# A change to a kernel

A Trainium2 kernel in raw Bass. Each change is traced through the code before it is run; then its result is given, and at the end why.

## The inputs

From the reference program:

~~~python
kernel_name = 'mk_flamingo_gated_d2_seqx_r8_46d15c'
~~~

The reference program's inputs, by name, type and shape:

~~~text
x: float32 [2, 256, 128]
ctx_1024: float32 [2, 512, 128]
mask_1x1xSxS2_bk0: bool [1, 1, 256, 512]
mask_BxSxS2_bk1: bool [2, 256, 512]
g_xattn: float32 [2]
g_ffn: float32 [2]
L0_xattn_Wq: float32 [128, 128]
L0_xattn_bq: float32 [128]
L0_xattn_Wk: float32 [128, 128]
L0_xattn_bk: float32 [128]
L0_xattn_Wv: float32 [128, 128]
L0_xattn_bv: float32 [128]
L0_xattn_Wo: float32 [128, 128]
L0_xattn_bo: float32 [128]
L0_ffn_weight: float32 [128, 128]
L1_xattn_W_Q: float32 [1024, 128]
L1_xattn_b_Q: float32 [1024]
L1_xattn_W_K: float32 [1024, 128]
L1_xattn_b_K: float32 [1024]
L1_xattn_W_V: float32 [1024, 128]
L1_xattn_b_V: float32 [1024]
L1_xattn_W_out: float32 [128, 1024]
L1_xattn_b_out: float32 [128]
L1_ffn_Wg: float32 [128, 32]
L1_ffn_W1: float32 [32, 128, 64]
L1_ffn_W2: float32 [32, 64, 128]
L1_ffn_W3: float32 [32, 128, 64]
L1_ffn_Ws1: float32 [128, 128]
L1_ffn_Ws2: float32 [128, 128]
L1_ffn_Ws3: float32 [128, 128]
~~~

## The kernel

This version passes the check below. Parts that the changes do not touch are left out, as marked.

~~~python
import concourse.bass as bass
from concourse import mybir
from contextlib import ExitStack
F32 = mybir.dt.float32
F32R = mybir.dt.float32r
BF16 = mybir.dt.bfloat16
U8 = mybir.dt.uint8
ALU = mybir.AluOpType
ACT = mybir.ActivationFunctionType
X = mybir.AxisListType.X
P = 128
B, SQ, SK = 2, 256, 512
TOK = B * SQ
NT = TOK // P
NC = B * SK // P
NQ = SQ // P
NK = SK // P
LN_EPS = 1e-5
COL, NCOLS = {}, 0
for _name, _n in (("bq0", 1), ("bk0", 1), ("bq00", 1), ("bk00", 1), ("bq1", 8), ("bk1", 8), ("gates", 4), ("lo_k", 1), ("lo_q", 1),
                  ("neg_half", 4), ("bv0", 1), ("bv1", 8)):
    COL[_name], NCOLS = slice(NCOLS, NCOLS + _n), NCOLS + _n
FAR = 1.7e38
EXPERTS, HID, TOP = 32, 64, 4
CAP = 4 * TOK * TOP // EXPERTS
PAIRS = EXPERTS // 2
HALVES = PAIRS + 1
LEAD = 6
NS, NP, NCOL = 3, 6, 8
NV = 4
NV1 = 3
NKQ = 3
class Block:
    def __init__(self, m, layer, b, g, first):
        self.m, self.layer, self.b, self.g, self.first = m, layer, b, g, first
        self.heads, self.width, self.depth = ((4, 32, 8), (2, 64, 64))[layer]
        self.groups = (4, 8)[layer]
# ... lines 38 to 46 stand in the diff
        for b in range(B):
            for g in range((4, 8)[layer]):
                blocks.append(Block(len(blocks), layer, b, g, first))
                first = blocks[-1].end
# ... lines 51 to 56 stand in the diff
LN01_AT = 6
Y_DONE = {(k.layer, k.b): k.out_at + 1 for k in BLOCKS if k.g == k.groups - 1}
LATE_JOBS = {"ln": 7, "logits": 8, "rank": 13, "turn_gate": 15}
LATE_ROUTER = {4: (0, 1), 6: (3,), 9: (6,), 10: (8, 9, 10), 13: (12,)}
HIDDEN_AT = {e: (e,) for e in range(2 * STEPS)}
HIDDEN_AT.update({STEPS: (), STEPS + 1: (STEPS,), STEPS + 2: (STEPS + 1,), STEPS + 3: (STEPS + 2, STEPS + 3)})
def make_plan():
    before = [("k", 0), ("kn", 0), ("ln", 0, 0), ("q", 0), ("qn", 0)]
# ... lines 65 to 71 stand in the diff
        for half in range(2):
# ... lines 73 to 78 stand in the diff
            plan.setdefault(Y_DONE[0, b] + o, []).append(job)
    after = {}
    for o, name in ((4, "ln"), (6, "logits"), (11, "rank"), (13, "turn_gate")):
        for b in range(B):
            job = (name, 3, b) if name == "ln" else (name, b)
            if b:
                after.setdefault(LATE_JOBS[name], []).append(job)
            else:
                plan.setdefault(Y_DONE[1, b] + o, []).append(job)
    order = before + [j for t in sorted(plan) for j in plan[t]] + [j for o in sorted(after) for j in after[o]]
    number = {j: n for n, j in enumerate(order)}
    last = [j for o in after for j in after[o]]
    place, count = {}, [0, 0]
    for j in order:
        i = 1 if j in last else number[j] % 2
# ... lines 94 to 96 left out
    for j in order:
        if j[0] in ("k", "q", "kn", "qn"):
            count += 1
# ... lines 100 to 112 stand in the diff
EXPERT_PIECES = (slice(0, 6), slice(6, 12), slice(12, HALVES))
PIECES_FROM = 14
VALUES_AT = {4: (0, (0, 1, 2, 3)), 20: (1, (0,)), 22: (1, (1,)), 29: (1, (2,)), 37: (1, (3,))}
def mixes(k):
    return k.b + 1 if k.layer == 0 else k.m - 5
# ... lines 118 to 121 left out
def unit(u):
    k = [k for k in BLOCKS if k.first <= u < k.end][0]
    return (k, *divmod(u - k.first, NQ))
def build(nc, a, out):
    ctx = ExitStack()
    with ctx:
        def sb(name, shape, dt=F32):
            return ctx.enter_context(nc.sbuf_tensor(name, shape, dt))
        def sem(name):
            return ctx.enter_context(nc.semaphore(name))
        bank = [ctx.enter_context(nc.psum_tensor(f"bank{i}", [P, 512], F32)) for i in range(8)]
        score_bank = bank[0:2]
        turn_bank = bank[2:4]
        mix_bank, y_bank = bank[4], bank[7]
# ... lines 136 to 143 left out
        bq0, bk0, bv0, bq1, bk1, bv1 = (cols[:, COL[n]] for n in ("bq0", "bk0", "bv0", "bq1", "bk1", "bv1"))
# ... lines 145 to 147 left out
        x_sb = sb("x_sb", [P, NT, P])
        xn = sb("xn", [P, NT, P])
# ... lines 150 to 152 left out
        stats = sb("stats", [P, NT, 6])
        mv = sb("mv", [P, NT, 2])
        veps = sb("veps", [P, NT])
        rstd = sb("rstd", [P, NT])
        tmp = sb("tmp", [P, NQ, P])
        masked = sb("masked", [P, NS, SK])
        probs = sb("probs", [P, NP, SK])
        neg_max = sb("neg_max", [P, NCOL])
        sums = sb("sums", [P, NCOL])
# ... lines 162 to 167 stand in the diff
        w00T = shared[:, 0:256].rearrange("p (i c) -> p i c", i=2)
        w0T = shared[:, 256:768].rearrange("p (i c) -> p i c", i=4)
        mask0 = shared[:, 768:1280].bitcast(BF16).rearrange("p (t k) -> p t k", t=NQ)
        ctxT = shared[:, 1280:2304]
        v_flat = shared[:, 2304:2816].rearrange("p (k c) -> p k c", k=NK)
# ... lines 173 to 179 left out
        bo0 = sb("bo0", [P, P])
# ... lines 181 to 194 left out
        q1 = sb("q1", [P, NKQ, 2, 2, SQ], F32R)
        q1_high, q1_both = q1[:, :, :, 0, :], q1[:, :, :, 1, :]
        small = sb("small", [P, 5 * P])
# ... lines 198 to 204 stand in the diff
        wg = sb("wg", [P, EXPERTS])
        we2 = sb("we2", [P, HALVES, P])
        m0_u8 = we2[:, 4:6, :].rearrange("p e c -> p (e c)").bitcast(U8).rearrange("p (t k) -> p t k", t=NQ)
        m1_u8 = we2[:, 0:4, :].rearrange("p e c -> p (e c)").bitcast(U8).rearrange("p (b t k) -> p b t k", b=B, t=NQ)
# ... lines 209 to 222 stand in the diff
        def w1_values(n, g):
            return (w1_early if g < 4 else w1_late)[:, g % 4:g % 4 + 2, n, 2, :]
        flat = probsT[:, :, :, :, :].rearrange("p a h k q -> p (a h k q)")
        silu = flat[:, 2048:3072].rearrange("p (i t) -> p i t", i=2)
        hidT = masked
# ... lines 228 to 234 left out
        homes = [t[:, c:c + 512] for t, begin, end in ((parts, 3072, 6144), (early, 0, 3072), (low_flat, 0, 1024), (query_flat, 0, 1024),
                                                       (parts, 0, 3072), (ctx_flat, 0, 2048)) for c in range(begin, end, 512)]
# ... lines 237 to 244 left out
        ld = {n: sem("ld_" + n) for n in (
            "x0", "x1", "ctx0", "ctx1", "cols", "ident", "had", "w00", "w0", "w0v", "bo0", "m0", "w1", "bo1", "m1", "fw", "wg", "moe0", "moe1", "moe2")}
        late_ready = sem("late_ready")
# ... lines 248 to 259 left out
        exped = sem("exped")
        recipped = sem("recipped")
        normed = sem("normed")
        turned = sem("turned")
# ... lines 264 to 269 stand in the diff
        half_done = sem("half_done")
        high_ready = sem("high_ready")
        split_step = sem("split_step")
# ... lines 273 to 276 left out
        val_ready = sem("val_ready")
# ... lines 278 to 315 left out
        def freed(job):
            return job_free[PLACE[job][0]], PLACE[job][1] + 1
# ... lines 318 to 322 left out
        def _(sp):
# ... lines 324 to 329 left out
            sp.dma_start(x_sb[:, NQ:NT, :], a["x"][:, NQ:NT, :]).then_inc(ld["x1"], 16)
# ... lines 331 to 375 left out
            own = [slice(64 * h, 64 * h + 64) for h in range(2)]
            def stack_k(k):
                i, s = k.m % 2, k.m % NKQ
                sp.wait_ge(*freed(("k", k.m)))
                sp.wait_ge(scored, BLOCKS[k.m - NKQ].end)
                for h in range(2):
                    sp.dma_start(k1_both[own[h], s, h, :].bitcast(F32), k1_low[own[h], i, :].bitcast(F32)).then_inc(k_stacked[s], 16)
                    sp.dma_start(k1_both[own[1 - h], s, h, :].bitcast(F32), k1_high[own[h], s, :].bitcast(F32)).then_inc(k_stacked[s], 16)
            def stack_q(k):
                i, s = k.m % 2, k.m % NKQ
                sp.wait_ge(*freed(("q", k.m)))
                sp.wait_ge(scored, BLOCKS[k.m - NKQ].end)
                for h in range(2):
                    sp.dma_start(q1[own[h], s, h, :, :].bitcast(F32),
                                 q1_split[own[h], i, 0, :].bitcast(F32).unsqueeze(1).to_broadcast([64, 2, SQ])).then_inc(q_stacked[s], 16)
                    sp.dma_start(q1_both[own[1 - h], s, h, :].bitcast(F32),
                                 q1_split[own[h], i, 1, :].bitcast(F32)).then_inc(q_stacked[s], 16)
            for t in sorted(PLAN):
                for j in PLAN[t]:
                    if j[0] in ("k", "q") and BLOCKS[j[1]].layer == 1:
                        (stack_k if j[0] == "k" else stack_q)(BLOCKS[j[1]])
                        n = j[1] - PIECES_FROM
                        if j[0] == "q" and 0 <= n < 9:
                            w, name, part = (we1, we3, we2)[n % 3], ("we1", "we3", "we2")[n % 3], EXPERT_PIECES[n // 3]
                            sp.wait_ge(projected_out, B)
# ... lines 401 to 416 left out
            sp.wait_ge(job_done, jobs_done(range(8)))
            for b in range(B):
                sp.wait_ge(*freed(("turn_gate", b)))
# ... lines 420 to 427 left out
        def _(pool):
            late = [0]
            def publish_late(ins):
                late[0] += 1
                ins.then_inc(late_ready, 1)
                pool.wait_ge(late_ready, late[0])
            def rstd_of(n, b):
# ... lines 435 to 438 left out
                if (n, b) in BY_POOL:
                    pool.wait_ge(rstd_ready, LN[n, b] + 1)
                    for i in ts:
# ... lines 442 to 448 stand in the diff
            def split(high, low, full, ready):
                splits[0] += 1
                pool.tensor_scalar(high, full, 1.0, 1.0, ALU.mult, ALU.mult).then_inc(split_step, 1)
                pool.wait_ge(split_step, splits[0])
                pool.tensor_tensor(low, full, high.bitcast(F32), ALU.subtract).then_inc(ready, 1)
            def split_part(what, n):
# ... lines 455 to 459 left out
                else:
                    pool.wait_ge(ld["w1"], 16)
                    if n == 4:
                        pool.wait_ge(scored, TOTAL // 2)
                    split(w1_part(0, n), w1_part(1, n), w1_full[:, n, :, :], w1_split)
            def split_weights(n):
                d, which = divmod(n, 3)
                pool.wait_ge(ld[f"moe{d // 3}"], 48)
                if n < 6:
                    pool.wait_ge(scored, TOTAL // 2)
                elif n < 12:
                    pool.wait_ge(job_done, jobs_done(range(4)))
# ... lines 472 to 474 left out
                else:
                    pool.wait_ge(job_done, jobs_done(range(8)))
# ... lines 477 to 488 left out
            publish_late(pool.memset(val[:, 0, :, :], 0.0))
            publish_late(pool.memset(q0[:, 0, :, :].bitcast(F32), 0.0))
            publish_late(pool.memset(q0[:, 1:4, :, :].bitcast(F32), 0.0))
# ... lines 492 to 495 left out
            pool.tensor_scalar(mask0[:, :, :], m0_u8[:, :, :], FAR, -FAR, ALU.mult, ALU.add).then_inc(mask_ready[0], 1)
            pool.wait_ge(fw_ready, 1)
            publish_late(pool.memset(val[:, 1:NV, :, :], 0.0))
            def values(b, g):
# ... lines 500 to 507 stand in the diff
                bo = (bo0, bo1)[layer]
                pool.tensor_scalar(bo[:, :], bo[:, :], tanh_g[:, layer:layer + 1], 1.0, ALU.mult, ALU.mult).then_inc(bias_scaled, 1)
            def add_bias(layer, b):
                pool.wait_ge(bias_scaled, layer + 1)
                pool.wait_ge(*normed_rows(2 * layer, b))
# ... lines 513 to 519 stand in the diff
                if t in (10, 43):
                    scale_bias(int(t > 10))
                for b in range(B):
                    if t == (13, 16)[b]:
                        add_bias(0, b)
                    if t == Y_DONE[0, b] + 14:
# ... lines 526 to 531 stand in the diff
                    split_part(*SPLIT_AT[t])
                if t in WEIGHTS_AT:
                    split_weights(WEIGHTS_AT[t])
                if t == LN01_AT + 1:
# ... lines 536 to 542 left out
                    rstd_of(3, 0)
                if t >= 12 and t % 2 == 0 and t < 12 + 2 * B * NQ:
                    pool.wait_ge(ld["m1"], 16)
                    b, i = divmod((t - 12) // 2, NQ)
# ... lines 547 to 553 stand in the diff
                                                    fill=0.0, base=0, pattern=[[1, P]], channel_multiplier=-1))
            for e in range(2 * STEPS):
                for n in WEIGHTS_LATER.get(e, ()):
                    split_weights(n)
# ... lines 558 to 561 left out
        def _(act):
            act.dma_start(cols[:, :], a["cols"]).then_inc(ld["cols"], 16)
            act.dma_start(w00T[:, :, :], a["w00T"]).then_inc(ld["w00"], 16)
            act.dma_start(ident[:, :], a["ident"]).then_inc(ld["ident"], 16)
            def exp(u):
# ... lines 567 to 575 stand in the diff
                k, h, qt = unit(u)
                act.wait_ge(turned, u + 1)
                if k.m >= 2:
                    act.wait_ge(mixed, k.m - 1)
                act.activation(probsT[:, k.m % 2, h, :, qt * P:qt * P + P],
                               turn_bank[u % 2][:, :].rearrange("p (k q) -> p k q", q=P),
                               ACT.Copy).then_inc(copied[u % 2], 1)
# ... lines 583 to 595 stand in the diff
                if name in ("k", "q"):
                    k = BLOCKS[j[1]]
                    cols = SK if name == "k" else SQ
                    i, row = k.m % 2, slice(k.g, k.g + 1)
                    if k.layer == 0:
                        high, sign, bias = ((high_q, lo_q, minus_bq0), (high_k, lo_k, minus_bk0))[name == "k"]
                        act.wait_ge(minus_ready, 2)
                        act.activation(high, job_bank[:, 0:cols], ACT.Identity, bias=bias[:, 0:1],
                                       scale=sign[:, 0:1]).then_inc(high_ready, 1)
                        return
                    bias = (bq1, bk1)[name == "k"]
                    if name == "k":
                        act.wait_ge(scored, BLOCKS[k.m - NKQ].end)
# ... lines 609 to 615 left out
                    act.activation(high, job_bank[:, 0:cols], ACT.Identity, bias=bias[:, row]).then_inc(high_ready, 1)
                elif name == "kn":
                    act.activation(k1_high[:, j[1], :], job_bank[:, :], ACT.Identity, bias=bk0[:, 0:1]).then_inc(high_ready, 1)
                elif name == "qn":
                    act.activation(q1_split[:, j[1], 0, :], job_bank[:, 0:SQ], ACT.Identity, bias=bq0[:, 0:1]).then_inc(high_ready, 1)
                elif name == "ln":
                    ts = ln_tiles(*j[1:])
                    c = slice(ts[0] * P, (ts[-1] + 1) * P)
                    if j[1] == 2:
                        act.activation(x1_high[:, c], job_bank[:, 0:SQ], ACT.Copy).then_inc(x1_high_ready, 1)
                    elif j[1] == 3:
                        act.activation(xnT[:, 0, c], job_bank[:, 0:SQ], ACT.Copy).then_inc(half_done, 1)
                        act.activation(x1_high[:, c], job_bank[:, 0:SQ], ACT.Copy).then_inc(x1_high_ready, 1)
                    else:
# ... lines 630 to 635 stand in the diff
                    act.activation(xqT[:, :], job_bank[:, 0:SQ], ACT.Copy).then_inc(free, 1)
                elif name == "logits":
                    act.wait_ge(lmax_ready, j[1] + 1)
                    for t in range(NQ):
                        ins = act.activation(ex[:, t, :], job_bank[:, t * EXPERTS:(t + 1) * EXPERTS], ACT.Exp,
                                             bias=lg[:, t:t + 1], accum_out=ls[:, t:t + 1])
                        ins.then_inc(*((free, 1) if t == NQ - 1 else (half_done, 1)))
                elif name == "turn_gate":
                    act.activation(gateT[j[1]], job_bank[0:EXPERTS, 0:SQ], ACT.Copy).then_inc(free, 1)
            act.wait_ge(warm_ready, 1)
            act.activation(warm[:, :], warm[:, :], ACT.Exp)
# ... lines 647 to 650 left out
            def attend(t):
                for k in BLOCKS:
                    if t == k.copy_at and (k.layer or k.g == 3):
# ... lines 654 to 664 left out
            def high_hid(e):
# ... lines 666 to 669 left out
                act.activation(hid_high[:, e % RING, 0:cols], hidT[:, e % RING, 0:cols], ACT.Copy).then_inc(high_hid_ready, 1)
            def copy_y(b):
# ... lines 672 to 674 left out
                act.activation(yT, moe_bank[b][:, 0:SQ], ACT.Copy).then_inc(yT_ready, 1)
# ... lines 676 to 695 left out
        def _(dve):
            steps = [0]
            def step(ins):
                steps[0] += 1
                ins.then_inc(dve_step, 1)
                dve.wait_ge(dve_step, steps[0])
            def steps_of(instructions):
                for ins in instructions:
                    steps[0] += 1
                    ins.then_inc(dve_step, 1)
# ... lines 706 to 712 left out
            def ln_norm(n, b):
                dve.wait_ge(rstd_ready, LN[n, b] + 1)
                for t in ln_tiles(n, b):
                    dve.tensor_scalar(xn[:, t, :], x_sb[:, t, :], mv[:, t, 0:1], rstd[:, t:t + 1],
                                      ALU.subtract, ALU.mult).then_inc(xn_ready, 1)
            def add_y(layer, b, gate):
                x = x_sb[:, NQ * b:NQ * b + NQ, :]
                y = (moe_bank[0][:, 0:SQ] if layer == 2 else y_bank[:, b * SQ:b * SQ + SQ]).rearrange("p (t c) -> p t c", c=P)
                if layer < 2:
                    dve.wait_ge(biased, (1, 2, 3, 4)[2 * layer + b])
                dve.scalar_tensor_tensor(out=x, in0=y, scalar=tanh_g[:, gate:gate + 1], in1=x,
                                         op0=ALU.mult, op1=ALU.add).then_inc(y_used, 1)
                dve.wait_ge(y_used, 2 * layer + b + 1)
            def mask_max(u):
                k, h, qt = unit(u)
                dve.wait_ge(scored, u + 1)
                if u >= NS:
                    dve.wait_ge(exped, u - NS + 1)
                mask = mask0[:, qt, :] if k.layer == 0 else mask1[:, k.b, qt, :]
                c = u % NCOL
                dve.tensor_tensor_reduce(out=masked[:, u % NS, :], in0=score_bank[u % 2][:, :], in1=mask,
                                         scale=-float(k.depth) ** -0.5, scalar=3.0e38, op0=ALU.add, op1=ALU.min,
                                         accum_out=neg_max[:, c:c + 1]).then_inc(maxed, 1)
# ... lines 736 to 743 stand in the diff
                dve.wait_ge(turned, u + 1)
                if k.m >= 2:
                    dve.wait_ge(mixed, k.m - 1)
                dve.tensor_copy(probsT[:, k.m % 2, h, :, qt * P:qt * P + P],
                                turn_bank[u % 2][:, :].rearrange("p (k q) -> p k q", q=P)).then_inc(copied[u % 2], 1)
            def job(j):
                name, n = j[0], NUMBER[j]
                job_bank, free = job_banks[PLACE[j][0]], job_free[PLACE[j][0]]
                if name == "v0":
                    dve.wait_ge(job_done, n + 1)
# ... lines 754 to 759 stand in the diff
                        low, bank_in, bias, high = k1_low[:, j[1], :], job_bank[:, :], bk0, k1_high[:, j[1], :]
                    else:
                        low, bank_in, bias, high = q1_split[:, j[1], 1, :], job_bank[:, 0:SQ], bq0, q1_split[:, j[1], 0, :]
                    dve.scalar_tensor_tensor(out=low, in0=bank_in, scalar=bias[:, 0:1], in1=high.bitcast(F32),
                                             op0=ALU.add, op1=ALU.subtract).then_inc(free, 1)
                elif name == "v1":
                    two, half = j[1:]
                    dve.wait_ge(job_done, n + 1)
                    if two >= 1:
                        dve.wait_ge(mixed, 8 if two < NV1 else 8 + 2 * (two - NV1 + 1))
                    dve.tensor_copy(val1[:, two % NV1, 2 * half:2 * half + 2, :],
                                    job_bank[:, :].rearrange("p (k c) -> p k c", k=2)).then_inc(free, 1)
                elif name == "ln" and j[1] >= 2:
                    dve.wait_ge(x1_high_ready, 2 * (j[1] - 2) + j[2] + 1)
                    c = slice(j[2] * SQ, (j[2] + 1) * SQ)
                    dve.tensor_tensor(x1_low[:, c], job_bank[:, 0:SQ], x1_high[:, c].bitcast(F32), ALU.subtract).then_inc(free, 1)
                elif name in ("k", "q"):
                    k = BLOCKS[j[1]]
                    i, row = k.m % 2, slice(k.g, k.g + 1)
                    if k.layer == 0:
                        dve.wait_ge(high_ready, HIGHS[j])
                        if name == "k":
                            dve.scalar_tensor_tensor(out=k0[:, 0, :], in0=job_bank[:, :], scalar=bk00[:, 0:1], in1=high_k.bitcast(F32),
                                                     op0=ALU.add, op1=ALU.add).then_inc(free, 1)
                            return
                        for h in range(4):
                            r = slice(32 * h, 32 * h + 32)
                            ins = dve.scalar_tensor_tensor(out=q0[r, 0, h, :], in0=job_bank[r, 0:SQ], scalar=bq00[r, 0:1],
                                                           in1=high_q[r, :].bitcast(F32), op0=ALU.add, op1=ALU.add)
                            ins.then_inc(q0_ready if h < 3 else free, 1)
                        return
                    dve.wait_ge(high_ready, HIGHS[j])
                    if name == "k":
# ... lines 793 to 796 left out
                        low, bank_in, bias, high = k1_low[:, i, :], job_bank[:, :], bk1, k1_high[:, k.m % NKQ, :]
                    else:
# ... lines 799 to 802 left out
                        low, bank_in, bias, high = q1_split[:, i, 1, :], job_bank[:, 0:SQ], bq1, q1_split[:, i, 0, :]
                    dve.scalar_tensor_tensor(out=low, in0=bank_in, scalar=bias[:, row], in1=high.bitcast(F32),
                                             op0=ALU.add, op1=ALU.subtract).then_inc(free, 1)
            def quantise(b, part):
# ... lines 807 to 811 left out
                if part == 0:
                    dve.wait_ge(job_done, n + 1)
# ... lines 814 to 822 left out
                else:
# ... lines 824 to 826 left out
                    dve.wait_ge(*freed(j))
                    for t in range(NQ):
                        dve.tensor_scalar(xq[:, t, :], tmp[:, t, :], -8.0, qs[:, 1, t:t + 1], ALU.max, ALU.mult).then_inc(xq_ready, 1)
            def ternary(part):
# ... lines 831 to 838 left out
                elif part == 2:
                    step(dve.scalar_tensor_tensor(out=fs[:, 0, :], in0=fq[:, :], scalar=0.5, in1=fs[:, 1, :],
                                                  op0=ALU.is_gt, op1=ALU.subtract))
                    dve.tensor_scalar(fq[:, :], fs[:, 0, :], fcol[:, 1:2], None, ALU.mult).then_inc(fw_ready, 1)
            def feed_forward(b, o):
                if o == 0:
                    dve.wait_ge(projected_out, b + 1)
# ... lines 846 to 851 left out
                if o == 10:
                    j = ("ffn", b)
                    n = NUMBER[j]
                    job_bank, free = job_banks[PLACE[j][0]], job_free[PLACE[j][0]]
                    dve.wait_ge(job_done, n + 1)
                    x = x_sb[:, NQ * b:NQ * b + NQ, :]
                    dve.scalar_tensor_tensor(out=x, in0=job_bank[:, 0:SQ].rearrange("p (t c) -> p t c", c=P),
                                             scalar=tanh_g[:, 2:3], in1=x, op0=ALU.mult, op1=ALU.add).then_inc(free, 1)
                    dve.wait_ge(*freed(("ffn", b)))
                    ln_stats(2, b)
            def router(b, o):
                if o == 0:
                    dve.wait_ge(projected_out, B + 8 * b + 8)
# ... lines 865 to 869 left out
                if o == 7 - b:
                    dve.wait_ge(job_done, NUMBER["logits", b] + 1)
                    job_bank = job_banks[PLACE["logits", b][0]]
# ... lines 873 to 879 stand in the diff
                    steps_of([dve.max(top8[:, t, :], sc[:, t, :]) for t in range(NQ)])
                fourth = top8[:, :, TOP - 1:TOP].to_broadcast([P, NQ, EXPERTS])
                if o == 9:
                    steps_of([dve.tensor_tensor(above[:, :, :], sc[:, :, :], fourth, ALU.is_gt),
                              dve.tensor_tensor(equal[:, :, :], sc[:, :, :], fourth, ALU.is_equal)])
                    step(dve.tensor_reduce(lg[:, :], above[:, :, :], X, ALU.add))
                    step(dve.tensor_scalar(room[:, :], lg[:, :], -1.0, float(TOP), ALU.mult, ALU.add))
                if o == 10:
                    steps_of([dve.tensor_tensor_scan(run[:, t, :], ones32[:, :], equal[:, t, :], 0.0, ALU.mult, ALU.add)
                              for t in range(NQ)])
                    step(dve.tensor_tensor(run[:, :, :], run[:, :, :], room[:, :].unsqueeze(2).to_broadcast([P, NQ, EXPERTS]), ALU.is_le))
                    step(dve.tensor_tensor(run[:, :, :], run[:, :, :], equal[:, :, :], ALU.mult))
                    step(dve.tensor_tensor(sel[:, :, :], run[:, :, :], above[:, :, :], ALU.add))
                    dve.tensor_copy(sel_b[:, NQ * b:NQ * b + NQ, :], sel[:, :, :]).then_inc(sel_ready, 1)
                if o == 12:
                    j = ("rank", b)
                    n = NUMBER[j]
                    job_bank, free = job_banks[PLACE[j][0]], job_free[PLACE[j][0]]
                    dve.wait_ge(job_done, n + 1)
                    rank = job_bank[:, 0:NQ * EXPERTS].rearrange("p (t e) -> p t e", e=EXPERTS)
                    dve.scalar_tensor_tensor(out=kept[:, :, :], in0=rank, scalar=float(CAP), in1=sel[:, :, :],
                                             op0=ALU.is_lt, op1=ALU.mult).then_inc(free, 1)
                    dve.wait_ge(*freed(("rank", b)))
                    dve.tensor_tensor(wgt[:, :, :], kept[:, :, :], sc[:, :, :], ALU.mult).then_inc(wgt_ready, 1)
# ... lines 904 to 906 left out
            for dst, bias, sign in ((minus_bk0, bk00, lo_k), (minus_bq0, bq00, lo_q)):
                dve.tensor_scalar(dst[:, :], bias[:, :], sign[:, 0:1], None, ALU.mult).then_inc(minus_ready, 1)
            ln_norm(0, 0)
            dve.wait_ge(late_ready, 2)
# ... lines 911 to 915 left out
            dve.wait_ge(mask_ready[0], 1)
            for t in range(-LEAD, EXPERTS_AT):
                if t + LEAD - 1 == TOTAL // 2:
# ... lines 919 to 925 stand in the diff
                if 0 <= t - 1 < TOTAL and not on_act(t - 1):
                    copy_turned(t - 1)
                if t == LN01_AT:
# ... lines 929 to 933 left out
            def multiply(e):
# ... lines 935 to 939 left out
                dve.tensor_tensor(v, v, silu[:, e % 2, :], ALU.mult).then_inc(prod_ready, 1)
            def hidden(e):
# ... lines 942 to 944 left out
                if e % STEPS == QUADS:
                    dve.wait_ge(silu_ready, e + 1)
                    dve.wait_ge(v_ready, e + 1)
                    dve.tensor_tensor(hidT[:, i, 0:SQ], v[:, 0:SQ], silu[:, e % 2, 0:SQ], ALU.mult).then_inc(hid_ready, 1)
# ... lines 949 to 951 left out
                dve.tensor_tensor(hidT[:, i, :], v[:, :], gate_rows[n % GATE_SLOTS],
                                  ALU.mult).then_inc(hid_ready, 1)
# ... lines 954 to 979 left out
        def _(pe):
            def turn_tiles(dst, tiles, rows=P):
                for t, src in enumerate(tiles):
                    ins = pe.transpose(dst[0:rows, t * P:t * P + P], src, ident[:, :])
                return ins
# ... lines 985 to 988 left out
            def job(j):
# ... lines 990 to 993 left out
                if name in ("k", "q"):
                    k = BLOCKS[j[1]]
                    if k.layer == 1:
                        pe.wait_ge(w1_split, k.g + 1)
                        high, low = (w1_part(n, k.g)[:, 0 if name == "q" else 1, :] for n in range(2))
                        if name == "q":
                            pe.wait_ge(*freed(("ln", 2, k.b)))
                            c = slice(k.b * SQ, k.b * SQ + SQ)
                            ins = three(job_bank[:, 0:SQ], high, low, x1_high[:, c], x1_low[:, c])
                        else:
                            pe.wait_ge(ctx_split, 2 * k.b + 2)
                            c = slice(k.b * SK, k.b * SK + SK)
                            ins = three(job_bank[:, :], high, low, ctx_high[:, c], ctx_low[:, c])
                        ins.then_inc(job_done, 1)
                        return
                    pe.wait_ge(ld["w00"], 16)
                    if name == "q":
                        pe.wait_ge(*freed(("ln", 0, 0)))
                        ins = pe.matmul(job_bank[:, 0:SQ], w00T[:, 0, :], xnT[:, 0, 0:SQ], start=True, stop=True)
                    else:
                        pe.wait_ge(ld["ctx0"], 16)
                        ins = pe.matmul(job_bank[:, :], w00T[:, 1, :], ctxT[:, 0:SK], start=True, stop=True)
                elif name == "kn":
                    pe.wait_ge(ld["w0"], 16)
                    pe.wait_ge(ld[f"ctx{j[1]}"], 16)
                    ins = pe.matmul(job_bank[:, :], w0T[:, 1, :], ctxT[:, j[1] * SK:j[1] * SK + SK], start=True, stop=True)
                elif name == "qn":
                    pe.wait_ge(*freed(("ln", 0, j[1])))
                    ins = pe.matmul(job_bank[:, 0:SQ], w0T[:, 0, :], xnT[:, 0, j[1] * SQ:j[1] * SQ + SQ], start=True, stop=True)
                elif name == "v0":
                    pe.wait_ge(ld["w0v"], 16)
                    for i in range(NK):
                        c = (j[1] * NK + i) * P
                        ins = pe.matmul(job_bank[:, i * P:i * P + P], ctxT[:, c:c + P], w0T[:, 2, :], start=True, stop=True)
                elif name == "v1":
                    two, half = j[1:]
# ... lines 1030 to 1032 left out
                    for i in range(2):
                        c = (b * NK + 2 * half + i) * P
                        ins = three(job_bank[:, i * SQ:(i + 1) * SQ], ctx_high[:, c:c + P], ctx_low[:, c:c + P],
                                    w1_values(0, g), w1_values(1, g))
                elif name == "ln":
                    pe.wait_ge(*normed_rows(*j[1:]))
                    ins = turn_tiles(job_bank, [xn[:, t, :] for t in ln_tiles(*j[1:])])
                elif name == "turn_x":
                    pe.wait_ge(y_used, j[1] + 1)
                    ins = turn_tiles(job_bank, [x_sb[:, t, :] for t in ln_tiles(1, j[1])])
                elif name == "rotate":
                    pe.wait_ge(ld["had"], 16)
                    pe.wait_ge(*freed(("turn_x", j[1])))
                    b = j[1]
                    for t in range(NQ):
                        c = b * SQ + t * P
                        ins = pe.matmul(job_bank[:, t * P:t * P + P], xnT[:, 1, c:c + P], had[:, :], start=True, stop=True)
# ... lines 1050 to 1055 stand in the diff
                elif name == "ffn":
                    pe.wait_ge(*freed(("turn_fw",)))
                    pe.wait_ge(*freed(("turn_xq", j[1])))
                    for t in range(NQ):
                        ins = pe.matmul(job_bank[:, t * P:t * P + P], xqT[:, t * P:t * P + P], fwT[:, :], start=True, stop=True)
                elif name == "logits":
                    pe.wait_ge(ld["wg"], 16)
                    pe.wait_ge(*freed(("ln", 3, j[1])))
                    for t in range(NQ):
                        c = j[1] * SQ + t * P
                        ins = pe.matmul(job_bank[:, t * EXPERTS:(t + 1) * EXPERTS], xnT[:, 0, c:c + P], wg[:, :],
                                        start=True, stop=True)
                elif name == "rank":
                    pe.wait_ge(sel_ready, j[1] + 1)
                    for i in range(NQ):
                        t = j[1] * NQ + i
                        for s in range(t + 1):
                            ins = pe.matmul(job_bank[:, i * EXPERTS:(i + 1) * EXPERTS],
                                            (before_b if s == t else ones_b)[:, :], sel_b[:, s, :],
                                            start=(s == 0), stop=(s == t))
                else:
                    pe.wait_ge(wgt_ready, j[1] + 1)
                    ins = turn_tiles(job_bank, [wgt[:, t, :] for t in range(NQ)], rows=EXPERTS)
                ins.then_inc(job_done, 1)
            def scores(u):
# ... lines 1081 to 1085 left out
                if k.layer == 0:
                    if k.m == 0:
                        pe.wait_ge(*freed(("k", 0)))
                        if h < 3:
                            pe.wait_ge(q0_ready, h + 1)
                        else:
                            pe.wait_ge(*freed(("q", 0)))
                    else:
# ... lines 1094 to 1107 stand in the diff
            def mix(k):
                for i in range(2):
                    pe.wait_ge(copied[i], k.end // 2)
# ... lines 1111 to 1134 stand in the diff
                    pe.wait_ge(y_used, 2 * k.layer + k.b)
                for t in range(NQ):
                    c = k.b * SQ + t * P
                    ins = pe.matmul(y_bank[:, c:c + P], mixT[:, n % 2, t * P:t * P + P],
                                    w1_out[:, k.g, :] if k.layer else w0T[:, 3, :],
                                    start=((k.layer == 0 or k.g == 0) and t == 0),
                                    stop=(k.g == k.groups - 1), skip_group_check=True)
                ins.then_inc(projected_out, 1)
            def keep_busy(n):
                for _ in range(n):
                    pe.matmul(mix_bank[:, 0:SQ], val[:, 0, 0, :], val[:, 0, 0:2, :], start=True, stop=True)
            pe.wait_ge(late_ready, 1)
            keep_busy(4)
            for j in BEFORE:
                if j[0] == "ln":
                    pe.wait_ge(ld["ident"], 16)
                job(j)
                keep_busy({"kn": 1, "ln": 1, "qn": 4}.get(j[0], 0))
# ... lines 1153 to 1166 left out
            def up(e, which, out, ready):
# ... lines 1168 to 1175 left out
                for i, p in enumerate(range(2 * d, min(2 * d + 2, HALVES))):
                    ins = three(out[e % len(out)][:, i * SQ:(i + 1) * SQ], expert_part(0, which, p), expert_part(1, which, p),
                                x1_high[:, c], x1_low[:, c])
                ins.then_inc(ready, 1)
            def down(e):
                b, d = divmod(e, STEPS)
                if e == 0:
                    pe.wait_ge(mix_copied, mixes(BLOCKS[-1]))
# ... lines 1184 to 1190 left out
                for i, p in enumerate(range(2 * d, min(2 * d + 2, HALVES))):
# ... lines 1192 to 1195 left out
                    ins = pe.matmul(y, w_high, low, start=False, stop=(p == PAIRS), skip_group_check=True)
# ... lines 1197 to 1295 left out
~~~

## The check

Each version is built for the chip and then run in the instruction-level simulator with its race detector on. The run must end, and the outputs must be finite and agree with the reference within bounds. A version can fail by a data race, a semaphore race, a deadlock, NaN or inf, wrong values, a read of memory that it has not written, or a refusal by the build. The simulator fills memory that was never written with NaN and refuses most reads of bytes that still belong to an earlier tile.

## Change 1, to the kernel above

~~~diff
--- before.py
+++ after.py
@@ -38,9 +38,10 @@
         self.units = self.heads * NQ
         self.end = first + self.units
         last = layer == 1 and b == B - 1 and g == self.groups - 1
-        self.mix_at = self.end + (1 if last else (2, 3)[layer])
+        self.mix_at = self.end + (1 if last or (layer == 0 and g == 3) else (2, 3)[layer])
         self.copy_at = self.mix_at + (2 if layer == 1 and not last else 1)
-        self.out_at = self.copy_at + 1
+        self.unmix_at, self.remix_at = self.copy_at + 1, self.copy_at + 3
+        self.out_at = self.copy_at + (1 if layer else 5)
 def make_blocks():
     blocks, first = [], 0
     for layer in range(2):
@@ -51,6 +52,7 @@
     return blocks
 BLOCKS = make_blocks()
 TOTAL = BLOCKS[-1].end
+L1_AT = BLOCKS[8].first
 EXPERTS_AT = TOTAL - 1
 QUADS = PAIRS // 2
 STEPS = QUADS + 1
@@ -65,7 +67,7 @@
     plan = {1: [("v0", 0)]}
     for k in BLOCKS[8:]:
         plan.setdefault(k.first - (13 if k.g or k.b else 15), []).append(("k", k.m))
-        plan.setdefault(k.first - (11 if k.g or k.b else 12), []).append(("q", k.m))
+        plan.setdefault(k.first - 11, []).append(("q", k.m))
     for n, name in enumerate(("kn", "qn", "v0")):
         plan.setdefault(LN01_AT + 7 + n, []).append((name, 1))
     for two in range(8):
@@ -73,6 +75,9 @@
             plan.setdefault(BLOCKS[8 + 2 * two].first - 4 + 4 * half, []).append(("v1", two, half))
     plan.setdefault(18, []).append(("turn_fw",))
     plan.setdefault(LN01_AT + 5, []).append(("ln", 0, 1))
+    for k in (BLOCKS[3], BLOCKS[7]):
+        plan.setdefault(k.unmix_at, []).append(("unmix", k.b))
+        plan.setdefault(k.remix_at, []).append(("remix", k.b))
     for b in range(B):
         for o, job in ((1, ("turn_x", b)), (3, ("rotate", b)), (7, ("turn_xq", b)), (9, ("ffn", b)),
                        (13, ("ln", 2, b))):
@@ -100,13 +105,15 @@
             highs[j] = count
     return before, plan, after, number, place, highs
 BEFORE, PLAN, AFTER, NUMBER, PLACE, HIGHS = make_plan()
-MORE_ON_ACT = (36, 46, 48, 68, 70, 78, 80, 102, 110, 112)
+MORE_ON_ACT = (68, 70, 78, 80, 102, 110, 112)
 GATE_SLOTS = 4
 RING = 3
 LAG = 3
 WEIGHTS_AT = dict(zip((88, 90, 92, 94, 96, 98, 106, 107, 109, 110, 112, 113, 115, 116, 118, 119, 122, 123, 124, 125, 126, 127), range(22)))
 WEIGHTS_LATER = {0: (22,), 1: (23, 24), 2: (25, 26)}
 def on_act(u):
+    if u < L1_AT:
+        return u % 5 in (1, 3, 4)
     return u % 2 == 1 or u in MORE_ON_ACT
 SPLIT_AT = dict(zip((22, 32, 42, 49, 54, 58, 62, 66, 70, 74, 77, 80),
                     [("ctx", 0), ("ctx", 1)] + [("w1", g) for g in range(8)] + [("ctx", 2), ("ctx", 3)]))
@@ -162,6 +169,7 @@
         rsum = sb("rsum", [P, NCOL])
         probsT = sb("probsT", [P, 2, 4, NK, SQ])
         mixT = sb("mixT", [P, 2, SQ])
+        mix_sums = sb("mix_sums", [P, 2, SQ])
         val1 = sb("val1", [P, NV1, NK, 2 * P])
         val = val1[:, 1:3, :, :].rearrange("p n k c -> p (n k c)").rearrange("p (n k c) -> p n k c", n=NV, k=NK)
         shared = sb("shared", [P, 2816])
@@ -198,7 +206,9 @@
         fw, fq, fwT = (small[:, P * i:P * i + P] for i in range(3))
         fs = small[:, 3 * P:5 * P].rearrange("p (i c) -> p i c", i=2)
         fcol = sb("fcol", [P, 4])
+        mix_rsum = fs[:, 1, 0:32].rearrange("p (i s) -> p i s", i=2)
         xq = sb("xq", [P, NQ, P])
+        mix_rows = xq[:, :, :].rearrange("p t c -> p (t c)")
         xqT = sb("xqT", [P, SQ])
         qs = sb("qs", [P, 3, NQ])
         gateT = [xqT[0:EXPERTS, :], xq[0:EXPERTS, :, :].rearrange("p t c -> p (t c)")]
@@ -209,14 +219,13 @@
         lg = sb("lg", [P, NQ])
         ls = sb("ls", [P, NQ])
         lr = sb("lr", [P, NQ])
-        top8 = sb("top8", [P, NQ, 8])
-        room = sb("room", [P, NQ])
-        sel_b = sb("sel_b", [P, NT, EXPERTS], BF16)
+        top8 = fs[:, 1, 0:16].rearrange("p (t c) -> p t c", t=NQ)
+        room = fs[:, 1, 24:26]
+        sel_b = fs[:, 1, 32:96].bitcast(BF16).rearrange("p (t e) -> p t e", t=NT)
         ex, sc, above, equal, run, sel, kept = (small[:, 64 * i:64 * i + 64].rearrange("p (t e) -> p t e", t=NQ) for i in range(7))
         wgt = small[:, 4 * P - 64:4 * P].rearrange("p (t e) -> p t e", t=NQ)
-        ones32 = sb("ones32", [P, EXPERTS])
-        ones_b = sb("ones_b", [P, P], BF16)
-        before_b = sb("before_b", [P, P], BF16)
+        ones32 = fs[:, 1, P - EXPERTS:P]
+        ones_b, before_b = (bo0[:, c:c + P // 2].bitcast(BF16) for c in (0, P // 2))
         early = w1_early[:, :, :, :, :].rearrange("p g n i c -> p (g n i c)")
         def w1_part(n, g):
             return (w1_early if g < 4 else w1_late)[:, g % 4, n, :, :]
@@ -264,6 +273,7 @@
         copied = [sem("copied0"), sem("copied1")]
         mixed = sem("mixed")
         mix_copied = sem("mix_copied")
+        mix_half = sem("mix_half")
         projected_out = sem("projected_out")
         job_done = sem("job_done")
         job_free = [sem("job_free0"), sem("job_free1")]
@@ -442,7 +452,7 @@
                         pool.tensor_scalar(xn[:, i, :], x_sb[:, i, :], mv[:, i, 0:1], rstd[:, i:i + 1],
                                            ALU.subtract, ALU.mult).then_inc(xn_by_pool, 1)
             def norm(u):
-                pool.wait_ge(recipped, u + 1)
+                pool.wait_ge(recipped, u - L1_AT + 1)
                 p = probs[:, u % NP, :]
                 pool.tensor_scalar(p, p, rsum[:, u % NCOL:u % NCOL + 1], 1.0, ALU.mult, ALU.mult).then_inc(normed, 1)
             splits = [0]
@@ -500,8 +510,8 @@
                 if b:
                     pool.wait_ge(mixed, g + 1)
                 pool.wait_ge(*freed(("v0", b)))
-                cols_of = [x[:, :, :].rearrange("p k (h j c) -> p k h j c", h=4, j=4)[:, :, :, g, :] for x in (val[:, g, :, :], v_flat)]
-                pool.tensor_scalar(cols_of[0], cols_of[1], 1.0, 1.0, ALU.mult, ALU.mult).then_inc(val_ready, 1)
+                slots, own = [x[:, :, :].rearrange("p k (h j c) -> p k h j c", h=4, j=4) for x in (val[:, g, :, :], v_flat)]
+                pool.tensor_scalar(slots[:, :, :, 2 * (g % 2), :], own[:, :, :, g, :], 1.0, 1.0, ALU.mult, ALU.mult).then_inc(val_ready, 1)
             def scale_bias(layer):
                 pool.wait_ge(tanh_ready, 1)
                 pool.wait_ge(*((ld["bo1"], 32) if layer else (ld["bo0"], 16)))
@@ -513,7 +523,7 @@
                 x = x_sb[:, NQ * b:NQ * b + NQ, :]
                 pool.tensor_tensor(x, x, (bo0, bo1)[layer][:, :].unsqueeze(1).to_broadcast([P, NQ, P]), ALU.add).then_inc(biased, 1)
             for t in range(-LEAD, TOTAL):
-                if 0 <= t + LEAD - 3 < TOTAL:
+                if L1_AT <= t + LEAD - 3 < TOTAL:
                     norm(t + LEAD - 3)
                 if t in (8, 10):
                     publish_late(pool.memset(q1_high[:, :, t // 10, :].bitcast(F32), 0.0))
@@ -526,6 +536,11 @@
                         add_bias(1, b)
                 if t in VALUES_AT:
                     b, groups = VALUES_AT[t]
+                    if b == 0:
+                        pool.wait_ge(*freed(("v0", 0)))
+                        slots = val[:, :, :, :].rearrange("p n k (h j c) -> p n (k h) j c", h=4, j=4)
+                        for odd in range(2):
+                            publish_late(pool.memset(slots[:, odd::2, :, 2 * odd + 1, :], 1.0))
                     for g in groups:
                         values(b, g)
                 if t in SPLIT_AT:
@@ -547,7 +562,7 @@
                     pool.tensor_scalar(mask1[:, b, i, :], m1_u8[:, b, i, :], -FAR, 0.0, ALU.mult,
                                        ALU.add).then_inc(mask_ready[1], 1)
                 if t == TOTAL // 2 + 8:
-                    pool.wait_ge(normed, t + LEAD - 2)
+                    pool.wait_ge(normed, t + LEAD - 2 - L1_AT)
                     publish_late(pool.memset(ones32[:, :], 1.0))
                     publish_late(pool.memset(ones_b[:, :], 1.0))
                     publish_late(pool.affine_select(out=before_b[:, :], in_=ones_b[:, :], compare_op=ALU.is_gt,
@@ -567,9 +582,13 @@
                 act.wait_ge(maxed, u + 1)
                 if u >= NP:
                     act.wait_ge(turned, u - NP + 1)
-                if u >= NCOL:
-                    act.wait_ge(recipped, u - NCOL + 1)
                 c = u % NCOL
+                if u < L1_AT:
+                    act.activation(probs[:, u % NP, :], masked[:, u % NS, :], ACT.Exp, scale=-1.0,
+                                   bias=neg_max[:, c:c + 1]).then_inc(exped, 1)
+                    return
+                if u >= L1_AT + NCOL:
+                    act.wait_ge(recipped, u - L1_AT - NCOL + 1)
                 act.activation(probs[:, u % NP, :], masked[:, u % NS, :], ACT.Exp, scale=-1.0,
                                bias=neg_max[:, c:c + 1], accum_out=sums[:, c:c + 1]).then_inc(exped, 1)
             def copy_turned(u):
@@ -583,13 +602,14 @@
             def mix_copy(k):
                 n = mixes(k)
                 act.wait_ge(mixed, k.m + 1)
-                if n >= 3:
-                    act.wait_ge(projected_out, n - 2)
-                bias = bv1[:, k.g:k.g + 1] if k.layer else bv0[:, 0:1]
-                act.activation(mixT[:, n % 2, :], mix_bank[:, 0:SQ], ACT.Identity, bias=bias).then_inc(mix_copied, 1)
+                if k.layer == 0:
+                    act.activation(mix_sums[:, :, :], mix_bank[:, :].rearrange("p (i q) -> p i q", i=2), ACT.Copy).then_inc(mix_copied, 1)
+                    return
+                act.wait_ge(projected_out, n - 2)
+                act.activation(mixT[:, n % 2, :], mix_bank[:, 0:SQ], ACT.Identity, bias=bv1[:, k.g:k.g + 1]).then_inc(mix_copied, 1)
             def job(j):
                 name, n = j[0], NUMBER[j]
-                if name in ("v0", "v1", "ffn", "rank", "rotate"):
+                if name in ("v0", "v1", "ffn", "rank", "rotate", "unmix"):
                     return
                 job_bank, free = job_banks[PLACE[j][0]], job_free[PLACE[j][0]]
                 act.wait_ge(job_done, n + 1)
@@ -630,6 +650,8 @@
                         act.activation(xnT[:, j[1] % 3, c], job_bank[:, 0:SQ], ACT.Copy).then_inc(free, 1)
                 elif name == "turn_x":
                     act.activation(xnT[:, 1, j[1] * SQ:(j[1] + 1) * SQ], job_bank[:, 0:SQ], ACT.Copy).then_inc(free, 1)
+                elif name == "remix":
+                    act.activation(mixT[:, (j[1] + 1) % 2, :], job_bank[:, 0:SQ], ACT.Identity, bias=bv0[:, 0:1]).then_inc(free, 1)
                 elif name == "turn_fw":
                     act.activation(fwT[:, :], job_bank[:, 0:P], ACT.Copy).then_inc(free, 1)
                 elif name == "turn_xq":
@@ -736,8 +758,8 @@
             def recip(u):
                 c = u % NCOL
                 dve.wait_ge(exped, u + 1)
-                if u >= NCOL:
-                    dve.wait_ge(normed, u - NCOL + 1)
+                if u >= L1_AT + NCOL:
+                    dve.wait_ge(normed, u - L1_AT - NCOL + 1)
                 dve.reciprocal(rsum[:, c:c + 1], sums[:, c:c + 1]).then_inc(recipped, 1)
             def copy_turned(u):
                 k, h, qt = unit(u)
@@ -754,6 +776,15 @@
                     if j[1]:
                         dve.wait_ge(val_ready, 4)
                     dve.tensor_copy(v_flat, job_bank[:, :].rearrange("p (k c) -> p k c", k=NK)).then_inc(free, 1)
+                elif name == "unmix":
+                    dve.wait_ge(job_done, n + 1)
+                    slots = job_bank[:, :].rearrange("p (i s two c) -> p i s two c", i=2, two=2, c=8)
+                    step(dve.reciprocal(mix_rsum[:, :, :], slots[:, :, :, 1, 0]))
+                    rows = mix_rows[:, :].rearrange("p (s i g c) -> p s i g c", i=2, g=2, c=8)
+                    for i in range(2):
+                        r = mix_rsum[:, i, :].rearrange("p (s g) -> p s g", g=2).unsqueeze(3).to_broadcast([P, 8, 2, 8])
+                        ins = dve.tensor_tensor(rows[:, :, i, :, :], slots[:, i, :, 0, :].rearrange("p (s g) c -> p s g c", g=2), r, ALU.mult)
+                        ins.then_inc(*((free, 1) if i else (mix_half, 1)))
                 elif name in ("kn", "qn"):
                     dve.wait_ge(high_ready, HIGHS[j])
                     if name == "kn":
@@ -873,7 +904,7 @@
                     logits = job_bank[:, 0:NQ * EXPERTS].rearrange("p (t e) -> p t e", e=EXPERTS)
                     dve.tensor_reduce(lg[:, :], logits, X, ALU.max, negate=True).then_inc(lmax_ready, 1)
                 if o == 8:
-                    dve.wait_ge(late_ready, 9)
+                    dve.wait_ge(late_ready, 11)
                     dve.wait_ge(*freed(("logits", b)))
                     step(dve.reciprocal(lr[:, :], ls[:, :]))
                     step(dve.tensor_tensor(sc[:, :, :], ex[:, :, :], lr[:, :].unsqueeze(2).to_broadcast([P, NQ, EXPERTS]), ALU.mult))
@@ -919,7 +950,7 @@
                     dve.wait_ge(mask_ready[1], B * NQ)
                 if 0 <= t + LEAD - 1 < TOTAL:
                     mask_max(t + LEAD - 1)
-                if 0 <= t + LEAD - 3 < TOTAL:
+                if L1_AT <= t + LEAD - 3 < TOTAL:
                     recip(t + LEAD - 3)
                 for j in PLAN.get(t - 1, ()):
                     job(j)
@@ -1050,6 +1081,13 @@
                 elif name == "turn_xq":
                     pe.wait_ge(xq_ready, NQ * (j[1] + 1))
                     ins = turn_tiles(job_bank, [xq[:, t, :] for t in range(NQ)])
+                elif name == "unmix":
+                    pe.wait_ge(mix_copied, j[1] + 1)
+                    ins = turn_tiles(job_bank, [mix_sums[:, i, t * P:t * P + P] for i in range(2) for t in range(NQ)])
+                elif name == "remix":
+                    pe.wait_ge(mix_half, j[1] + 1)
+                    pe.wait_ge(*freed(("unmix", j[1])))
+                    ins = turn_tiles(job_bank, [mix_rows[:, t * P:t * P + P] for t in range(NQ)])
                 elif name == "turn_fw":
                     pe.wait_ge(fw_ready, 1)
                     ins = turn_tiles(job_bank, [fq[:, :]])
@@ -1094,14 +1132,14 @@
                         pe.wait_ge(stacked0[k.m % 4], 80 * turns_of_stack0(k.m))
                     pe.matmul(dst, q0[:, k.m % 4, h, q], k0[:, k.m % 4, :], start=True, stop=True).then_inc(scored, 1)
                 else:
-                    pe.wait_ge(late_ready, 6)
+                    pe.wait_ge(late_ready, 8)
                     s = k.m % NKQ
                     pe.wait_ge(k_stacked[s], 64 * turns_of_stack(k.m))
                     pe.wait_ge(q_stacked[s], 64 * turns_of_stack(k.m))
                     pe.matmul(dst, q1_high[:, s, h, q], k1_high[:, s, :], start=True, stop=False)
                     pe.matmul(dst, q1_both[:, s, h, q], k1_both[:, s, h, :], start=False, stop=True).then_inc(scored, 1)
             def turn(u):
-                pe.wait_ge(normed, u + 1)
+                pe.wait_ge(*((exped, u + 1) if u < L1_AT else (normed, u - L1_AT + 1)))
                 if u >= 2:
                     pe.wait_ge(copied[u % 2], u // 2)
                 turn_tiles(turn_bank[u % 2], [probs[:, u % NP, i * P:i * P + P] for i in range(NK)]).then_inc(turned, 1)
@@ -1111,24 +1149,24 @@
                 if k.layer == 0:
                     pe.wait_ge(val_ready, k.m + 1)
                     v = val[:, k.g, :, :]
-                    first, last = k.g == 0, k.g == k.groups - 1
+                    first, last = k.g % 2 == 0, k.g % 2 == 1
                 else:
                     two, odd = divmod(k.m - 8, 2)
                     for half in range(2):
                         pe.wait_ge(*freed(("v1", two, half)))
                     v = val1[:, two % NV1, :, odd * P:odd * P + P]
                     first = last = True
-                if first and k.m:
+                if k.m and (k.layer or k.g == 0):
                     pe.wait_ge(mix_copied, mixes(k) - 1)
-                w = k.width
+                w, c = k.width, 0 if k.layer else SQ * (k.g // 2)
                 for i in range(NK):
                     for h in range(k.heads):
-                        ins = pe.matmul(mix_bank[w * h:w * h + w, 0:SQ], v[:, i, w * h:w * h + w],
+                        ins = pe.matmul(mix_bank[w * h:w * h + w, c:c + SQ], v[:, i, w * h:w * h + w],
                                         probsT[:, k.m % 2, h, i, :], start=(first and i == 0), stop=(last and i == NK - 1))
                 ins.then_inc(mixed, 1)
             def project_out(k):
                 n = mixes(k)
-                pe.wait_ge(mix_copied, n)
+                pe.wait_ge(*((mix_copied, n) if k.layer else freed(("remix", k.b))))
                 if k.layer == 1 and k.g == 0:
                     pe.wait_ge(ld["bo1"], 32)
                 if (k.layer == 0 or k.g == 0) and (k.layer or k.b):
~~~

### Trace

1. Hunks in order.
   - Block: layer 0 g=3 gets `mix_at = end+1`; new `unmix_at`, `remix_at`; layer 0 `out_at = copy_at + 5`.
   - `L1_AT`.
   - Plan: every "q" goes to `k.first - 11`; "unmix" and "remix" jobs are added.
   - `on_act`: new rule for u < L1_AT.
   - New SBUF `mix_sums`. `mix_rsum`, `top8`, `room`, `sel_b` and `ones32` are placed in `fs[:, 1]`; `mix_rows` aliases `xq`; `ones_b` and `before_b` alias `bo0`.
   - Semaphore `mix_half`.
   - Pool: norm only for layer 1, counts offset by L1_AT; `values` writes slots 0 or 2; two new memsets of 1.0.
   - ACT: exp without sums in layer 0; `mix_copy` to `mix_sums`; remix copy.
   - DVE: recip offsets, unmix job, `late_ready` 11.
   - PE: unmix and remix transposes, `late_ready` 8, turn waits on `exped`, mix bank columns, `project_out` wait.

2. Schedule numbers. Layer 0 blocks have 4·2 = 8 units, so block 3 ends at 32 and block 7 at 64. Layer 1 blocks have 2·2 = 4 units: block 8 starts at 64, block 16 at 96, and TOTAL is 128. L1_AT = 64.
   Block 3: mix_at 33, copy_at 34, unmix 35, remix 37, out_at 39, so `Y_DONE[0, 0]` = 40.
   Block 7: mix_at 65, copy_at 66, unmix 67, remix 69, out_at 71, `Y_DONE[0, 1]` = 72.
   Before the change block 3 had mix_at 34, copy_at 35, out_at 36 and Y_DONE 37. Y_DONE has moved three steps later for both batches.

3. Does any plan entry depend on the order between Y_DONE entries and `k.first` entries? The PE job for a layer 1 "q" has `pe.wait_ge(*freed(("ln", 2, k.b)))` and then reads `x1_high[:, c]`. So ("ln", 2, b) must be issued on PE before the first "q" of that batch.
   - Before: ("ln", 2, 0) at 37+13 = 50, ("q", 8) at 64-12 = 52. For b=1: 69+13 = 82 against 96-11 = 85. Both in order.
   - After: ("ln", 2, 0) at 40+13 = 53, ("q", 8) at 64-11 = 53. For b=1: 72+13 = 85 and 96-11 = 85. Both pairs now share a step.

4. Which comes first within step 53? `for k in BLOCKS[8:]` appends the "q" entries at the top of `make_plan`. The loop holding `(13, ("ln", 2, b))` appends at `plan.setdefault(Y_DONE[0, b] + o, []).append(job)`, after it. Other entries near there: ("k", 8) at 49, ("k", 9) at 55, ("v1", 0, 0) at 60, ("ffn", 0) at 49. So `plan[53]` is [("q", 8), ("ln", 2, 0)], with the LayerNorm second.

5. Might PE take them in another order? The PE loop over PLAN is left out. However, `order = before + [j for t in sorted(plan) for j in plan[t]] + ...` gives NUMBER, and consumers wait with `act.wait_ge(job_done, n + 1)` where every job increments `job_done` once. That numbering fixes plan-list order as the intended issue order, with ("q", 8) one number before ("ln", 2, 0). `freed(job)` returns `PLACE[job][1] + 1` on the job's bank semaphore; with consecutive numbers the two sit on opposite banks, and the wanted value includes the LayerNorm's own release.

6. Following it: PE reaches ("q", 8) and waits for the release of ("ln", 2, 0). That release is the DVE instruction writing `x1_low[:, c]`, `.then_inc(free, 1)`. It waits on `x1_high_ready`, which ACT increments after `act.wait_ge(job_done, n + 1)` for the LayerNorm job. That `job_done` comes from `turn_tiles(job_bank, [xn...])` on PE, behind the blocked wait. ACT and DVE also stand at ("q", 8), ACT on its `job_done`. The cycle is PE waiting on work that its own later instruction must produce; no other engine can supply it.

7. Can anything hang or fail before t = 53? `late_ready`: the two new memsets run at t=4, before the q1 memsets at t=8 and t=10, so 6 becomes 8 and 9 becomes 11. The counts agree. `pool.wait_ge(normed, t + LEAD - 2 - L1_AT)` at t=72 is 12; norm has run for u = 64..75, which is 12. This closes.

8. Is the memset of 1.0 in `val` ordered against `keep_busy`, which reads `val[:, 0, ...]`? Pool waits `*freed(("v0", 0))`, whose PE job is issued after those matmuls; the Trainium skill states that matmuls complete in program order. Closed. Even slots g=0,2 use j=0 and 1, odd ones j=2 and 3; the rest is zeroed by the earlier memsets.

9. PSUM mix: g=0,1 accumulate in columns 0:256, g=2,3 in 256:512. The start at g=2 clears the bank's bits; the Trainium skill's PSUM page says bits are cleared, not data. The first group is already stopped at g=1, so its sums survive. Each head writes its own 32-partition quadrant, so the four starts do not disturb each other.

10. Unmix shapes: four transposes fill 512 columns as (i, t, h, pair, two, c): i=2, s=16, two=2, c=8. Reciprocal reads `slots[:, :, :, 1, 0]`, [P, 2, 16], matching `mix_rsum`. `rows` is (s=8, i, g, c), so channel order is group 2i+g. Each tensor_tensor has one PSUM input, legal for VectorE. `step` separates the reciprocal from its reader.

11. Aliases: `mix_rsum` takes `fs[:, 1, 0:32]`; the ternary work on `fs` is finished before `fw_ready`, ahead of turn_fw at 18. `sel_b` takes 32:96 and `ones32` 96:128, disjoint. `bo0` is overwritten at t=72, after `add_bias(0, 1)` at 16 on the same engine, with Pool's own waits on `split_step` between. `mix_rows` for b=0 is read by remix at 37, before quantise, which waits a later `job_done`. For b=1 the unmix write follows a `job_done` later than turn_xq 0. No fault here.

12. Weighing: the arithmetic of the unmix path holds, and the counts agree. The certain fault is step 53: ("q", 8) is listed before ("ln", 2, 0), and PE waits there for a result that only its next job can start. It holds on every schedule, and the same pairing recurs at step 85 for batch 1. The unseen part is the PE plan loop, whose order is pinned by NUMBER. The forecast is a deadlock.

Verdict before the run: it deadlocks (chance of passing: 6 in 100).

### Result

The version deadlocked.

~~~text
DeadlockException: Deadlock detected!
simulate(): machine quiescent with 13 timeline(s) still parked — deadlock:
  Core 0: ACT waits for PE, PE waits for ACT.
  Core 0: ACT is stuck at I-1188 (EventSemaphore, just before kernel.py:636): job_done (Sem144) is 18 and must be >= 19. PE I-3823 (Matmult, kernel.py:1019) would add 1, but comes 2 instructions after I-3821, where PE is stuck; 62 more instructions would add to it.
  Core 0: PE is stuck at I-3821 (Matmult, kernel.py:1017): job_free1 (Sem146) is 9 and must be >= 10. ACT I-1634 (Activation, kernel.py:662) would add 1, but comes 268 instructions after I-1188, where ACT is stuck; 32 more instructions would add to it.
  Core 0: SP is stuck at I-144 (EventSemaphore, just before kernel.py:399): job_free0 (Sem145) is 9 and must be >= 10. ACT I-1299 (Activation, kernel.py:654) would add 1, but comes 72 instructions after I-1188, where ACT is stuck; 29 more instructions would add to it.
  Core 0: DVE is stuck at I-2218 (EventSemaphore, just before kernel.py:835): high_ready (Sem148) is 7 and 
~~~

## Trying a fix

Steps 4 to 6 found it: job 18 is ("q", 8), so ACT wants job_done 19; PE wants job_free1 10, the release of job 19, ("ln", 2, 0). Batch 1 repeats this at 85. Each batch's first "q" needs a step after its "ln".

~~~diff
--- before.py
+++ after.py
@@ -68,5 +68,5 @@
     for k in BLOCKS[8:]:
         plan.setdefault(k.first - (13 if k.g or k.b else 15), []).append(("k", k.m))
-        plan.setdefault(k.first - 11, []).append(("q", k.m))
+        plan.setdefault(k.first - (11 if k.g else 10), []).append(("q", k.m))
     for n, name in enumerate(("kn", "qn", "v0")):
         plan.setdefault(LN01_AT + 7 + n, []).append((name, 1))
~~~

The first queries move to 54 and 86, one step after ("ln", 2, b) at 53 and 85, and before their scores, likely issued at 58 and 90. One-step gaps already occurred between a "k" job and reuse of its bank. NUMBER, PLACE and HIGHS follow the new order. The risk is a left-out wait tied to the old order, or a fault in the new mix path that the deadlock hid; both seem less likely than a pass. Chance of passing: 72 in 100.

The patched version passed the check.

The pass confirms that placing ("q", 8) after ("ln", 2, 0) ends the deadlock, and that the run then completes with the new mix path; it was not run on a chip. The patch cures the fault. The batch 1 query was moved by the same edit, so that half was not tested alone. Given up is one step of lead of each batch's first query before its scores. The step numbers given for those scores were a guess at left-out lines.

## Why change 1 failed

The plan lists are the issue order of an in-order engine, so a job may wait only for releases of jobs listed before it. The rule comes from `pe.wait_ge(*freed(("ln", 2, k.b)))` at the head of each layer 1 query. Before the change, steps 50 before 52 and 82 before 85 protected that wait. A chip would be harmed too: the Trainium skill's page on hangs lists unsatisfiable semaphore waits as a cause.

The trace in hindsight. The forecast of a deadlock was right. Steps 3, 4 and 6 decided it: both jobs at 53, the query listed first, PE waiting on its next job. Step 5 rested on the left-out PE loop; the stop at number 18 settles that order for batch 0. The second collision, at step 85, was not reached by the failing run; the patched version moves that query to 86. The checks in steps 7 to 11 on memsets, PSUM columns and aliases are not contradicted by the patched version's pass, though step 8 saw only the `keep_busy` calls in the printed lines.

To carry over. When a change shifts steps in a static job plan, recompute each consumer's and producer's step on the same in-order engine, and on a tie check which loop appends first. A job that waits for another's release must not be listed before it.
